# A change to a kernel

A Trainium2 kernel in Tile. Each change is traced through the code before it is run; then its result is given, and at the end why.

## The inputs

The reference program's inputs, by name, type and shape:

~~~text
x: float32 [6250, 160]
src: int32 [100000]
dst: int32 [100000]
edge_attr_10: float32 [100000, 10]
edge_attr_12: float32 [100000, 12]
edge_attr_3: float32 [100000, 3]
edge_attr_4: float32 [100000, 4]
edge_attr_64: float32 [100000, 64]
edge_attr_8: float32 [100000, 8]
node_vec1: float32 [6250, 1]
node_vec1_n2: float32 [6250, 1]
node_vec1_n3: float32 [6250, 1]
L0_gnn_W_sc0: float32 [64, 64]
L0_gnn_W_sc1: float32 [32, 32]
L0_gnn_W_l1_0: float32 [64, 64]
L0_gnn_W_l1_1: float32 [32, 32]
L0_gnn_W_fc1: float32 [12, 100]
L0_gnn_W_fc2: float32 [100, 192]
L0_gnn_W_l2_0: float32 [96, 64]
L0_gnn_W_l2_1: float32 [96, 32]
L1_gnn_Ws_sc_a: float32 [64, 64]
L1_gnn_Wv_sc_a: float32 [32, 32]
L1_gnn_Ws_sc_c: float32 [64, 64]
L1_gnn_Wv_sc_c: float32 [32, 32]
L1_gnn_Ws_l1_a: float32 [64, 64]
L1_gnn_Wv_l1_a: float32 [32, 32]
L1_gnn_Ws_l1_c: float32 [64, 64]
L1_gnn_Wv_l1_c: float32 [32, 32]
L1_gnn_W_fc1: float32 [10, 100]
L1_gnn_W_fc2: float32 [100, 192]
L1_gnn_Ws_l2_a: float32 [96, 96]
L1_gnn_Wv_l2_a: float32 [96, 96]
L1_gnn_Ws_l2_c: float32 [96, 96]
L1_gnn_Wv_l2_c: float32 [96, 96]
L1_gnn_Ws_l3: float32 [96, 64]
L1_gnn_Wv_l3: float32 [96, 32]
L2_gnn_W_skip0: float32 [64, 96]
L2_gnn_W_skip1: float32 [32, 32]
L2_gnn_W_nl0: float32 [64, 64]
L2_gnn_W_nl1: float32 [32, 32]
L2_gnn_W_fc1: float32 [64, 64]
L2_gnn_W_fc2: float32 [64, 224]
L2_gnn_W_out_s: float32 [96, 96]
L2_gnn_W_out_v: float32 [128, 32]
L3_gnn_sc_w0: float32 [64, 64]
L3_gnn_sc_w1: float32 [32, 32]
L3_gnn_lin1_w0: float32 [64, 64]
L3_gnn_lin1_w1: float32 [32, 32]
L3_gnn_fc_w1: float32 [8, 64]
L3_gnn_fc_w2: float32 [64, 192]
L3_gnn_lin2_w0: float32 [96, 64]
L3_gnn_lin2_w1: float32 [96, 32]
L3_gnn_lin3_w: float32 [96, 1]
~~~

## The kernel

This version passes the check below. Parts that the changes do not touch are left out, as marked.

~~~python
import math
from contextlib import ExitStack
import numpy as np
import concourse.bass as bass
import concourse.tile as tile
from concourse import mybir
from concourse._compat import with_exitstack
from concourse.bass import ds
F32 = mybir.dt.float32
BF16 = mybir.dt.bfloat16
I32 = mybir.dt.int32
AF = mybir.ActivationFunctionType
# ... lines 13 to 18 left out
P = 128
NT = (N + P - 1) // P
NB = 7
JM = E // P
JR = E - JM * P
JC = JM + 1
SC = 11
NCHUNK = JM // SC
T = 832
CH = 8
G = 4
# ... lines 30 to 35 left out
C_X = math.cos(math.pi / 8)
I3 = 1.0 / math.sqrt(3.0)
LAYERS = (
# ... lines 39 to 43 left out
BN = 120
BK = (N + BN - 1) // BN
LASTN = N - (BK - 1) * BN
S = 16
LASTS = 2
EP = E + S * P
EVERY, LO, UP = slice(None), slice(0, 64), slice(64, 96)
@with_exitstack
def general(ctx: ExitStack, tc: tile.TileContext, a: dict, out: bass.AP, x_raw):
    nc = tc.nc
    const = ctx.enter_context(tc.tile_pool(name="g_const", bufs=1))
    dram = ctx.enter_context(tc.tile_pool(name="g_dram", bufs=1, space=DRAM))
# ... lines 56 to 58 left out
    skip = {li: dram.tile([NT // NB, P, NB, w], F32, name=f"g_skip{li}") for li, w in ((2, 192), (3, 160))}
# ... lines 60 to 75 left out
        st = stat.tile([P, 6], F32, name="bst")
# ... lines 77 to 108 left out
    for b in range(NT // NB):
        t0, t1 = b * NB, min((b + 1) * NB, NT - 1)
# ... lines 111 to 116 left out
    before = srt.tile([P, P], F32, name="before")
    nc.vector.tensor_scalar(before, jp, 0.0, None, op0=ALU.is_gt)
# ... lines 119 to 125 left out
    def sort(key, row, loc, base, tag):
# ... lines 127 to 155 left out
        past = srt.tile([NT - 1, T], F32, name="past")
        nc.vector.tensor_scalar(past, tile_no[: NT - 1, :], ends_c[: NT - 1, :], None, op0=ALU.is_ge)
        pb = srt_ps.tile([1, 2, 512], F32, name="ps_base")
        for s in range(2):
            nc.tensor.matmul(pb[:, s, : T // 2], lhsT=ones[: NT - 1, 0:1],
                             rhs=past[:, s * T // 2 : (s + 1) * T // 2], start=True, stop=True)
        width = 96 + 3 * (LAYERS[0]["mv"] if tag == "dst" else LAYERS[2]["mv"])
        nc.vector.tensor_scalar(base.rearrange("p (s t) -> p s t", s=2), pb[:, :, : T // 2],
# ... lines 164 to 174 left out
        slot = hi
        nc.vector.tensor_copy(slot, pos)
        nc.vector.tensor_scalar(row, slot, 10, 10, op0=ALU.arith_shift_right,
                                op1=ALU.logical_shift_left)
        part = srt.tile([P, JC], I32, name="part")
        nc.vector.tensor_scalar(part, slot, P - 1, 3, op0=ALU.bitwise_and,
                                op1=ALU.logical_shift_left)
        nc.vector.tensor_tensor(row, row, part, ALU.bitwise_or)
        nc.vector.tensor_scalar(part, slot, 7, CH - 1, op0=ALU.arith_shift_right,
                                op1=ALU.bitwise_and)
        nc.vector.tensor_tensor(row, row, part, ALU.bitwise_or)
    def scatter(rec, rec_in, width, row, idx, loc, i_idx, i_loc, tag, extra=None):
        for c in range(NCHUNK + 1):
            j0, n, rows = (c * SC, SC, P) if c < NCHUNK else (JM, 1, JR)
# ... lines 189 to 192 left out
            else:
                nc.sync.dma_start(st[:rows, 0:1, :], rec_in[JM * P : E, :].rearrange(
                    "(p j) c -> p j c", j=1))
            nc.scalar.copy(st[:rows, :n, i_idx].bitcast(I32), idx[:rows, j0 : j0 + n])
            nc.scalar.copy(st[:rows, :n, i_loc], loc[:rows, j0 : j0 + n])
            if extra is not None:
                extra(st, rows, j0, n)
            for j in range(n):
                d = nc.gpsimd.indirect_dma_start(
                    out=rec, out_offset=bass.IndirectOffsetOnAxis(
                        ap=row[:rows, j0 + j : j0 + j + 1], axis=0),
                    in_=st[:rows, j, :], in_offset=None)
                tc.declare_no_dep(d.ins, group=tag, reason="each edge has a row of its own")
                tc.add_to_no_dep_group(tag, d.ins)
                yield
    with tc.tile_pool(name="g_srt1", bufs=1) as srt1:
# ... lines 209 to 211 left out
        for _ in scatter(rec1, a["rec1"], R1, row1, key_src, loc1, IDX1, LOC1, "rec1"):
            pass
# ... lines 214 to 222 left out
    nc.vector.tensor_mul(rhat, rhat, rn[:, :, None].to_broadcast([P, JC, 3]))
    sort_stack.close()
    def unit_vectors(st, rows, j0, n):
        nc.scalar.copy(st[:rows, :n, 0:3], rhat[:rows, j0 : j0 + n, :])
        nc.scalar.copy(st[:rows, :n, 3:5], rhat[:rows, j0 : j0 + n, 0:2])
    rec2_writes = scatter(rec2, a["rec2"], R2, row2, key_dst, loc2, IDX2, LOC2, "rec2", unit_vectors)
    wp = ctx.enter_context(tc.tile_pool(name="g_weights", bufs=1))
    every, lo, up = slice(None), slice(0, 64), slice(64, 96)
    def weight(li, name, *scales):
        w = a[f"L{li}_{name}"]
        t = wp.tile(list(w.shape), F32, name=f"g_w_{name}")
# ... lines 234 to 237 left out
    def weights_in(li):
        if li == 0:
            return (weight(0, "as", (every, slice(0, 64), 1 / 8), (every, slice(64, 128), C_S / 8)),
                    weight(0, "av", (every, slice(0, 96), 32 ** -0.5),
                           (every, slice(96, 192), C_S * 32 ** -0.5)))
        if li == 1:
            return (weight(1, "as", (every, slice(128, 256), C_S)),
                    weight(1, "av", (every, slice(192, 384), C_S)))
# ... lines 246 to 250 left out
        if li in (0, 3):
# ... lines 252 to 254 left out
    def weights_out(li):
        if li == 0:
            f = C_X * 96 ** -0.5 * 8 ** -0.5
            return (weight(0, "os", (lo, every, f), (up, every, f * I3)),
                    weight(0, "ov", (every, every, f)))
        if li == 1:
            return (weight(1, "os", (every, every, C_X)), weight(1, "ov", (every, every, C_X)),
                    weight(1, "ms", (lo, every, 1 / 4), (up, every, I3 / 4)),
                    weight(1, "mv", (every, every, 1 / 4)))
        if li == 2:
            return (weight(2, "os", (every, every, 1 / 32)),
                    weight(2, "ov", (lo, every, 3 ** 0.5 / 32), (up, every, 1 / 32),
                           (slice(96, 128), every, 1.5 ** 0.5 / 32)))
        f, g = 96 ** -0.5 / 4, 0.1 * 96 ** -0.5 / 4
        angle = slice(64, 65)
        return (weight(3, "os", (lo, lo, f), (up, lo, f * I3), (lo, angle, g), (up, angle, g * I3)),
                weight(3, "ov", (every, every, f)))
# ... lines 272 to 275 left out
    def nodes_in(li, b, w, wk, pp):
        TW = LAYERS[li]["tw"]
        as_, av_ = w
        bt = slice(b * NB, (b + 1) * NB)
# ... lines 280 to 283 left out
        tb = wk.tile([P, NB, TW], F32, name="tb")
        SW = {2: 192, 3: 160}.get(li)
        sk = wk.tile([P, NB, SW], F32, name="sk") if SW else None
        for i in range(NB):
# ... lines 288 to 303 left out
            if li == 1:
# ... lines 305 to 308 left out
                nc.scalar.activation(tb[:, i, :], pa[:, 0, :160], AF.Copy, scale=attr(0, t))
# ... lines 310 to 316 left out
            mix(pa, 0, 64, 0, TW - 64, 0)
            sw = as_.shape[1] - 64
            mix(pa, TW, sw, 64, 96, TW - 64)
            own = pa[:, TW : TW + sw + 96]
            if li == 2:
                nc.scalar.copy(tb[:, i, :], pa[:, :TW])
                nc.vector.tensor_copy(sk[:, i, :], own)
                continue
            nc.scalar.activation(tb[:, i, :], pa[:, :TW], AF.Copy, scale=attr(0, t))
            if li == 0:
                nc.vector.scalar_tensor_tensor(xt, own, attr(0, t), xt, op0=ALU.mult, op1=ALU.add)
            else:
                nc.vector.tensor_scalar(sk[:, i, :], own, attr(0, t), None, op0=ALU.mult)
        nc.sync.dma_start(batch(table[li], b), tb)
        if sk is not None:
            nc.sync.dma_start(skip[li][b], sk)
    def edges(li, acc, filler):
        cfg = LAYERS[li]
        K, H, W, per, MV, TW = (cfg[k] for k in ("k", "h", "w", "per", "mv", "tw"))
        AW = 96 + 3 * MV
# ... lines 337 to 339 left out
        es = ExitStack()
        lp = es.enter_context(tc.tile_pool(name=f"g_ld{li}", bufs=3))
        wk = es.enter_context(tc.tile_pool(name=f"g_edge{li}", bufs=2))
        p_t = es.enter_context(tc.tile_pool(name=f"g_p_t{li}", bufs=1, space=PSUM))
        p_w = es.enter_context(tc.tile_pool(name=f"g_p_w{li}", bufs=2, space=PSUM))
        def part_a(c, half, rt, fc):
            g0 = half * G
            ge = lp.tile([P, G, TW], F32, name="ge")
            for g in range(G):
                nc.gpsimd.indirect_dma_start(
                    out=ge[:, g, :], out_offset=None, in_=table[li],
                    in_offset=bass.IndirectOffsetOnAxis(
                        ap=rt[:, g0 + g, i_idx : i_idx + 1].bitcast(I32), axis=0))
# ... lines 353 to 357 left out
            nc.scalar.copy(ft, pf)
# ... lines 359 to 365 left out
            pw = p_w.tile([P, G, 256], F32, name="pw")
            for g in range(G):
                nc.tensor.matmul(pw[:, g, :W], lhsT=hh[:, g, :], rhs=w2, start=True, stop=True)
            return c, g0, rt, ge, pw
        def part_b(c, g0, rt, ge, pw):
            gs = slice(g0, g0 + G)
            oh = wk.tile([P, G, P], F32, name="oh")
            nc.vector.tensor_tensor(oh, iota1[:, None, :].to_broadcast([P, G, P]),
                                    rt[:, gs, i_loc : i_loc + 1].to_broadcast([P, G, P]),
                                    ALU.is_equal)
            msg = wk.tile([P, G, AW], F32, name="msg")
            mvec = msg[:, :, 96:].rearrange("p g (c m) -> p g c m", c=3)
            e0 = ge[:, :, 0:64]
            e1 = ge[:, :, 64:160].rearrange("p g (c u) -> p g c u", c=3)
            y0 = None if li == 2 else rt[:, gs, 0:1]
            yv = rt[:, gs, 0:3] if li == 2 else rt[:, gs, 1:4]
            yv32 = yv[:, :, :, None].to_broadcast([P, G, 3, 32])
            tt = nc.vector.tensor_tensor
            t1 = wk.tile([P, G, 2, 64], F32, name="t1")
            if li == 2:
                tt(msg[:, :, 0:64], pw[:, :, 0:64], e0, ALU.mult)
                tt(t1[:, :, 1, :], pw[:, :, 64:128], e0, ALU.mult)
            else:
                tt(t1, pw[:, :, 0:128].rearrange("p g (k u) -> p g k u", k=2),
                   e0[:, :, None, :].to_broadcast([P, G, 2, 64]), ALU.mult)
                tt(msg[:, :, 0:64], t1[:, :, 0, :], y0.to_broadcast([P, G, 64]), ALU.mult)
            tt(mvec[:, :, :, 0:64], t1[:, :, 1:2, :].to_broadcast([P, G, 3, 64]),
               yv[:, :, :, None].to_broadcast([P, G, 3, 64]), ALU.mult)
            pr = wk.tile([P, G, 3, 32], F32, name="pr")
            tt(pr, e1, yv32, ALU.mult)
            dot = wk.tile([P, G, 32], F32, name="dot")
            nc.vector.tensor_reduce(dot, pr.rearrange("p g c u -> p g u c"), AX.X, ALU.add)
            tt(msg[:, :, 64:96], pw[:, :, 160:192], dot, ALU.mult)
            if li == 2:
                tt(mvec[:, :, :, 64:96], e1, pw[:, :, None, 128:160].to_broadcast([P, G, 3, 32]),
                   ALU.mult)
                e5 = ge[:, :, 64:224].rearrange("p g (c u) -> p g c u", c=5)
                y5 = rt[:, gs, 0:5]
                cr = wk.tile([P, G, 3, 32], F32, name="cr")
                tt(cr, e5[:, :, 1:4, :], y5[:, :, 2:5, None].to_broadcast([P, G, 3, 32]), ALU.mult)
                tt(pr, e5[:, :, 2:5, :], y5[:, :, 1:4, None].to_broadcast([P, G, 3, 32]), ALU.mult)
                tt(cr, cr, pr, ALU.subtract)
                tt(mvec[:, :, :, 96:128], cr, pw[:, :, None, 192:224].to_broadcast([P, G, 3, 32]),
                   ALU.mult)
            else:
                wy = wk.tile([P, G, 32], F32, name="wy")
                tt(wy, pw[:, :, 128:160], y0.to_broadcast([P, G, 32]), ALU.mult)
                tt(mvec[:, :, :, 64:96], e1, wy[:, :, None, :].to_broadcast([P, G, 3, 32]), ALU.mult)
            t0 = c * CH + g0
            _, at = nc.values_load_multi_w_load_instructions(
                base[0:1, t0 : t0 + G], engines=[mybir.EngineType.DVE], min_val=0,
                max_val=(NT - 1) * AW,
                skip_runtime_bounds_check_because="a count of at most NT - 1 bucket ends, times AW")
            for g in range(G):
                pg = p_t.tile([P, AW], F32, name="pg", bufs=2)
                nc.tensor.matmul(pg, lhsT=oh[:, g, :], rhs=msg[:, g, :], start=True, stop=True)
                s = acc[:, ds(at[g], AW)]
                nc.vector.tensor_add(s, s, pg)
        pending = None
        for c in range(T // CH):
            rt = lp.tile([P, CH, width], F32, name="rt")
            nc.sync.dma_start(rt, rec[c * CH * P : (c + 1) * CH * P, :].rearrange(
                "(p g) c -> p g c", g=CH))
            fc = wk.tile([P, CH * K], F32, name="fc")
            nc.scalar.copy(fc.rearrange("p (g k) -> p g k", g=CH),
                           rt[:, :, cfg["fe"] : cfg["fe"] + K])
            for half in range(CH // G):
                got = part_a(c, half, rt, fc)
                if pending is not None:
                    part_b(*pending)
                pending = got
                filler()
        part_b(*pending)
        es.close()
# ... lines 440 to 443 left out
    def nodes_out(li, b, acc, w, wk, pp):
        MV = LAYERS[li]["mv"]
        AW = 96 + 3 * MV
        sk = None
        if li >= 2:
            sk = wk.tile([P, NB, 192 if li == 2 else 160], F32, name="sk_out")
            nc.sync.dma_start(sk, skip[li][b])
# ... lines 451 to 453 left out
        for i in range(NB):
            t = b * NB + i
            nk, deep = (2, 1) if li == 1 else (1, 2)
# ... lines 457 to 462 left out
            pt = pp.tile([MV, 4, nk, P], F32, name="pt_out", bufs=deep)
            for k in range(4):
                rows = 96 if k == 0 else MV
                o = t * AW + (0 if k == 0 else 96 + (k - 1) * MV)
                if li == 1:
                    nc.tensor.matmul(pt[:, k], lhsT=acc[:, o : o + rows], rhs=dg, start=True, stop=True)
                else:
                    nc.tensor.transpose(pt[:rows, k, 0, :], acc[:, o : o + rows], ident)
            at = wk.tile([MV, 4, nk, P], F32, name="at")
            if MV > 96:
                nc.scalar.copy(at[:96, 0:1], pt[:96, 0:1])
                nc.scalar.copy(at[:, 1:4], pt[:, 1:4])
            else:
                nc.scalar.copy(at, pt)
# ... lines 477 to 503 left out
            if li == 2:
                os_ = wk.tile([P, 192], F32, name="os_")
                nc.vector.tensor_add(os_, po[:, :192], sk[:, i, :])
# ... lines 507 to 510 left out
                nc.vector.tensor_mul(vec3(gv[:, 64:]), natural(os_[:, 96:]),
                                     sg[:, 64:96, None].to_broadcast([P, 32, 3]))
# ... lines 513 to 523 left out
        mid = float(np.float32(two_pi - hi))
# ... lines 525 to 535 left out
        pi = float(np.nextafter(np.float32(math.pi), np.float32(0)))
# ... lines 537 to 540 left out
        for k, part in enumerate((sk, conv)):
            nc.vector.tensor_mul(part, part, cs[:, k].to_broadcast([P, NB, 160]))
# ... lines 543 to 549 left out
    def no_filler():
        pass
    def rec2_filler():
        for _ in range(2):
            next(rec2_writes, None)
    acc, acc_width, acc_stack = None, 0, ExitStack()
    for li in range(5):
        with tc.tile_pool(name=f"g_nodes{li}", bufs=2) as wk, \
                tc.tile_pool(name=f"g_nodes_ps{li}", bufs=2, space=PSUM) as pp:
            w_out = weights_out(li - 1) if li > 0 else None
            w_in = weights_in(li) if li < 4 else None
            for b in range(NT // NB):
                if li > 0:
                    nodes_out(li - 1, b, acc, w_out, wk, pp)
# ... lines 564 to 568 left out
        if width != acc_width:
# ... lines 570 to 572 left out
            pool = acc_stack.enter_context(tc.tile_pool(name=f"g_acc{li}", bufs=1, side="right"))
            acc, acc_width = pool.tile([P, width], F32, name="acc"), width
        cut = width // 2 if li > 0 else width
        nc.vector.memset(acc[:, :cut], 0.0)
        if cut < width:
            nc.gpsimd.memset(acc[:, cut:], 0.0)
        edges(li, acc, rec2_filler if li < 2 else no_filler)
        if li == 1:
            for _ in rec2_writes:
                pass
    acc_stack.close()
@with_exitstack
def gnn_kernel(ctx: ExitStack, tc: tile.TileContext, a: dict, out: bass.AP):
    nc = tc.nc
    shared = ctx.enter_context(tc.tile_pool(name="shared", bufs=1))
    dram = ctx.enter_context(tc.tile_pool(name="dram", bufs=1, space=DRAM))
# ... lines 589 to 591 left out
    with tc.If(irregular != 0) as arms:
        general(tc, a, out, x_raw)
    with arms.Else():
        f.layers()
class Fast:
# ... lines 597 to 603 stand in the diff
        self.skip = {li: dram.tile([BK, BN, w], F32, name=f"skip{li}") for li, w in ((2, 192), (3, 160))}
    def prologue(self):
        nc, tc, a, sh = self.nc, self.tc, self.a, self.shared
        jp = sh.tile([P, P], I32, name="jp")
        nc.gpsimd.iota(jp, pattern=[[1, P]], base=0, channel_multiplier=-1)
        self.ident = sh.tile([P, P], F32, name="ident")
        nc.vector.tensor_scalar(self.ident, jp, 0.0, None, op0=ALU.is_equal)
        self.before = sh.tile([P, P], F32, name="before")
        nc.vector.tensor_scalar(self.before, jp, 0.0, None, op0=ALU.is_gt)
# ... lines 613 to 625 left out
        es = ExitStack()
        pro = es.enter_context(tc.tile_pool(name="pro", bufs=1))
        pro_ps = es.enter_context(tc.tile_pool(name="pro_ps", bufs=1, space=PSUM))
# ... lines 629 to 640 left out
        step = 9
        for b in range(0, BK - 1, step):
            b1 = min(b + step, BK - 1)
# ... lines 644 to 656 left out
        for i, name in enumerate(("dst", "src")):
# ... lines 658 to 660 left out
            for b in range(BK):
                hit = pro.tile([P, JC], BF16, name="hit", bufs=4)
                nc.vector.tensor_scalar(hit, ids[name], float(b), None, op0=ALU.is_equal)
                if name == "src":
                    junk = pro.tile([P, JC], BF16, name="junk", bufs=2)
                    nc.scalar.activation(junk, hit, AF.Copy, accum_out=count[:, b : b + 1])
# ... lines 667 to 697 left out
        nc.vector.scalar_tensor_tensor(self.off, ends, -1.0, po[:, 0, :], op0=ALU.add, op1=ALU.add)
        with tc.tile_pool(name="nodes0", bufs=2) as wk, \
                tc.tile_pool(name="nodes0_ps", bufs=4, space=PSUM) as pp:
            w = self.weights_in(0, wk)
            live = []
# ... lines 703 to 709 stand in the diff
    def weight(self, pool, li, name, *scales):
        w = self.a[f"L{li}_{name}"]
        t = pool.tile(list(w.shape), F32, name=f"w{li}_{name}")
        self.nc.sync.dma_start(t, w)
        for r, c, f in scales:
            self.nc.vector.tensor_scalar(t[r, c], t[r, c], f, None, op0=ALU.mult)
        return t
    def weights_in(self, li, p):
        w, q = self.weight, 32 ** -0.5
        if li == 0:
            return (w(p, 0, "as", (EVERY, slice(0, 64), 1 / 8), (EVERY, slice(64, 128), C_S / 8)),
                    w(p, 0, "av", (EVERY, slice(0, 96), q), (EVERY, slice(96, 192), C_S * q)))
        if li == 1:
            return (w(p, 1, "as", (EVERY, slice(128, 256), C_S)),
                    w(p, 1, "av", (EVERY, slice(192, 384), C_S)))
        if li == 2:
            return w(p, 2, "as"), w(p, 2, "av")
        return w(p, 3, "as", (EVERY, EVERY, 1 / 8)), w(p, 3, "av", (EVERY, EVERY, q))
    def weights_edge(self, li, p):
# ... lines 729 to 731 left out
        both = ((EVERY, EVERY, k ** -0.5),), ((EVERY, EVERY, h ** -0.5),)
        s1, s2 = both if li in (0, 3) else ((), ())
        w1, w2 = self.a[f"L{li}_w1r"], self.weight(p, li, "w2y", *s2)
        t = p.tile([P, h], F32, name=f"w{li}_w1r")
        for r in range(4):
            self.nc.sync.dma_start(t[32 * r : 32 * r + k, :], w1)
        for r in range(4):
            for rows, c, f in s1:
                q = slice(32 * r, 32 * r + k)
                self.nc.vector.tensor_scalar(t[q, c], t[q, c], f, None, op0=ALU.mult)
# ... lines 742 to 750 stand in the diff
                first, last = w(p, 1, f"m{n}t"), w(p, 1, f"o{n}")
                ps = pp.tile([96, 2 * width], F32, name="ps_w", tag="node")
                for k in range(2):
# ... lines 754 to 771 stand in the diff
        ve.tensor_scalar(s.bitcast(I32), v.bitcast(I32), 1, None, op0=ALU.arith_shift_right)
        ve.tensor_scalar(y.bitcast(I32), s.bitcast(I32), -1.0, float(0x5F3759DF), op0=ALU.mult, op1=ALU.add)
        ve.tensor_scalar(h, v, -0.5, None, op0=ALU.mult)
        one = y.shape[-1] == 1
        for _ in range(3):
# ... lines 777 to 784 left out
    def nodes_in(self, li, b, w, wk, pp):
        nc = self.nc
        TW = LAYERS[li]["tw"]
        as_, av_ = w
        xt = self.x[:BN, b, :]
        st = wk.tile([BN, 6], F32, name="bst")
# ... lines 791 to 803 stand in the diff
        if nk == 2:
# ... lines 805 to 824 stand in the diff
            rows = 64 if row == 0 else 96
# ... lines 826 to 832 stand in the diff
        if li in (0, 3):
            nc.scalar.activation(tb, pa[:, :TW], AF.Copy, scale=z)
# ... lines 835 to 852 stand in the diff
        xt = self.x[:BN, b, :]
# ... lines 854 to 887 stand in the diff
        if li < 2:
            if li == 1:
                am = wk.tile([BN, 2], F32, name="am")
                nc.vector.tensor_scalar(am, self.nvec[:BN, 0:2, b], self.attr(2, b), None, op0=ALU.mult)
            pv = po[:, v0 : v0 + 3 * nv].rearrange("p (c k w) -> p k w c", c=3, k=nk)
            for k in range(nk):
# ... lines 894 to 920 stand in the diff
        nc.vector.tensor_scalar(turns, ang, 1 / two_pi, None, op0=ALU.mult)
        nc.vector.tensor_scalar(turns, turns, 12582912.0, None, op0=ALU.add)
        nc.vector.tensor_scalar(turns, turns, 12582912.0, None, op0=ALU.subtract)
        for part in (hi, mid, two_pi - hi - mid):
            nc.vector.scalar_tensor_tensor(ang, turns, -part, ang, op0=ALU.mult, op1=ALU.add)
        red = wk.tile([BN, 2], F32, name="red")
        nc.vector.tensor_scalar(red[:, 0:1], ang, math.pi / 2, None, op0=ALU.add)
        nc.vector.tensor_scalar(turns, red[:, 0:1], math.pi, -two_pi, op0=ALU.is_gt, op1=ALU.mult)
        nc.vector.tensor_add(red[:, 0:1], red[:, 0:1], turns)
        nc.vector.tensor_copy(red[:, 1:2], ang)
        pi = float(np.nextafter(np.float32(math.pi), np.float32(0)))
# ... lines 932 to 943 stand in the diff
        nc.vector.memset(pos, 0.0)
        for b in range(BK):
            hit = wk.tile([P, JC], BF16, name="hit2", bufs=2)
            nc.vector.tensor_scalar(hit, self.src_b, float(b), None, op0=ALU.is_equal)
# ... lines 948 to 950 left out
            yield
            nc.vector.tensor_mul(cum, cum, hit)
            nc.vector.tensor_add(pos, pos, cum)
            yield
        nc.vector.tensor_copy(row, pos)
        yield
    def scatter(self, wk, row, key_dst, src_f, rhat):
# ... lines 958 to 960 left out
        def stage(c):
            j0, n, rows = chunks[c]
            st = wk.tile([P, SC, R2], F32, name="st", bufs=4)
            if rows == P:
                nc.sync.dma_start(st, a["rec2"][0 : JM * P, :].rearrange(
                    "(p j) c -> p j c", j=JM)[:, j0 : j0 + n, :])
            else:
                nc.sync.dma_start(st[:rows, 0:1, :], a["rec2"][JM * P : E, :].rearrange(
                    "(p j) c -> p j c", j=1))
            staged.append(st)
        for c, (j0, n, rows) in enumerate(chunks):
            while len(staged) < min(c + 3, len(chunks)):
                stage(len(staged))
            st, js = staged[c], slice(j0, j0 + n)
            nc.scalar.copy(st[:rows, :n, IDX2].bitcast(I32), key_dst[:rows, js])
            nc.scalar.copy(st[:rows, :n, LOC2], src_f[:rows, js])
            nc.scalar.copy(st[:rows, :n, 0:3], rhat[:rows, js, :])
            nc.scalar.copy(st[:rows, :n, 3:5], rhat[:rows, js, 0:2])
            yield
            for j in range(n):
                d = nc.gpsimd.indirect_dma_start(
                    out=self.rec2, out_offset=bass.IndirectOffsetOnAxis(
                        ap=row[:rows, j0 + j : j0 + j + 1], axis=0),
                    in_=st[:rows, j, :], in_offset=None)
                tc.declare_no_dep(d.ins, group="rec2", reason="each edge has a row of its own")
                tc.add_to_no_dep_group("rec2", d.ins)
                yield
    def sort_by_source(self, wk):
# ... lines 989 to 1005 left out
        yield
        nc.scalar.copy(src_f, row)
        nc.vector.tensor_mul(sq, rhat, rhat)
        nc.vector.tensor_reduce(n2, sq, AX.X, ALU.add)
        yield
        rn = sq[:, :, 0]
        self.inv_sqrt(rn, n2, sq[:, :, 1], sq[:, :, 2])
        nc.vector.tensor_mul(rhat, rhat, rn[:, :, None].to_broadcast([P, JC, 3]))
        yield
        yield from self.positions(wk, row)
        self.sorted_now = True
        yield from self.scatter(wk, row, key_dst, src_f, rhat)
    def layers(self):
        tc, nc = self.tc, self.nc
        es = ExitStack()
        wp = es.enter_context(tc.tile_pool(name="weights", bufs=1))
        sort_stack = ExitStack()
# ... lines 1023 to 1030 stand in the diff
                    pass
                sort_stack.close()
            self.edges(li, wp)
        es.close()
    def filler(self, li):
        if li < 2:
            for _ in range(3 if self.sorted_now else 2):
                next(self.sort, None)
    def edges(self, li, wp):
        nc, tc = self.nc, self.tc
        cfg = LAYERS[li]
        K, H, W, MV, TW = (cfg[k] for k in ("k", "h", "w", "mv", "tw"))
        AW = 96 + 3 * MV
        two = li == 2
        es = ExitStack()
        ld = es.enter_context(tc.tile_pool(name=f"ld{li}", bufs=4))
        gp = es.enter_context(tc.tile_pool(name=f"ge{li}", bufs=8))
        wk = es.enter_context(tc.tile_pool(name=f"edge{li}", bufs=2))
        nk = es.enter_context(tc.tile_pool(name=f"node{li}", bufs=1))
        p_w = es.enter_context(tc.tile_pool(name=f"p_w{li}", bufs=2, space=PSUM))
        p_h = es.enter_context(tc.tile_pool(name=f"p_h{li}", bufs=1, space=PSUM))
        p_g = es.enter_context(tc.tile_pool(name=f"p_g{li}", bufs=1, space=PSUM))
        p_n = es.enter_context(tc.tile_pool(name=f"p_n{li}", bufs=1, space=PSUM))
# ... lines 1054 to 1056 left out
        tt = nc.vector.tensor_tensor
        def slots(b):
            return S if b < BK - 1 else LASTS
        groups = [(b, g) for b in range(BK) for g in range(0, slots(b), G)]
        data, hid, gath, pws = {}, {}, {}, {}
        starts = self.start2 if two else self.start1
        def load(b):
            s = slots(b)
            at = nc.values_load(starts[0:1, b : b + 1], engines=[mybir.EngineType.SP], min_val=0, max_val=E,
                                skip_runtime_bounds_check_because="a count of edges, of which there are E")
            if two:
                rt = ld.tile([P, S, R2], F32, name="rt")
                nc.sync.dma_start(rt[:, :s, :], self.rec2[ds(at, s * P), :].rearrange("(p s) c -> p s c", s=s))
                loc = ld.tile([P, S], F32, name="loc")
                nc.vector.tensor_scalar(loc[:, :s], rt[:, :s, LOC2], float(-BN * b), None, op0=ALU.add)
                data[b] = rt, None, loc
                return
            rt = ld.tile([P, S, 8], F32, name="rt")
            nc.sync.dma_start(rt[:, :s, :], self.a["rec0"][ds(at, s * P), :].rearrange("(p s) c -> p s c", s=s))
# ... lines 1076 to 1080 left out
            nc.vector.tensor_scalar(loc[:, :s], rt[:, :s, 5].bitcast(I32), float(-BN * b), None, op0=ALU.add)
            data[b] = rt, ft, loc
        def hidden(b, half):
            s, (_, ft, _) = slots(b), data[b]
# ... lines 1085 to 1091 left out
            for r in range(two_q):
                q = slice(32 * (2 * half + r), 32 * (2 * half + r) + K)
# ... lines 1094 to 1097 left out
        def transposed(b, g):
            rt, _, _ = data[b]
            n = min(G, slots(b))
            fc = wk.tile([P, G, 64], F32, name="fc")
            nc.scalar.copy(fc[:, :n], rt[:, g : g + n, FE2 : FE2 + 64])
# ... lines 1103 to 1107 left out
            nc.scalar.copy(ft[:, : n // 2], pf[:, : n // 2])
            hid[b, g] = ft
        def hidden2(b, g):
            ft = hid.pop((b, g))
            n = min(G, slots(b))
# ... lines 1113 to 1119 left out
        def gather(b, g):
            rt, _, _ = data[b]
            ge = gp.tile([P, G, TW], F32, name="ge")
            for k in range(min(G, slots(b))):
                idx = rt[:, g + k, IDX2 : IDX2 + 1] if two else rt[:, g + k, 4:5]
# ... lines 1125 to 1127 left out
            gath[b, g] = ge
        def edge_weights(b, g):
            n = min(G, slots(b))
            rt = data[b][0]
            pw = p_w.tile([P, G, 256], F32, name="pw")
# ... lines 1133 to 1173 stand in the diff
                e5 = ge[:, :, 64:224].rearrange("p g (c u) -> p g c u", c=5)
                y5 = rt[:, gs, 0:5]
                cr = wk.tile([P, G, 3, 32], F32, name="cr")[:, :n]
                tt(cr, e5[:, :, 1:4, :], y5[:, :, 2:5, None].to_broadcast([P, n, 3, 32]), ALU.mult)
# ... lines 1178 to 1191 stand in the diff
                yield from self.nodes_in(li + 1, b, w_in, nk, p_n)
        AHEAD = 6
        live, pg = [], None
        loaded = 0
        def prepare(i):
# ... lines 1197 to 1200 left out
            while loaded < min(b + 2, BK):
# ... lines 1202 to 1206 left out
        if two:
# ... lines 1208 to 1214 left out
        for i, (b, g) in enumerate(groups):
            prepare(i + AHEAD)
            if g == 0:
                pg = p_g.tile([BN, AW], F32, name="pg")
            if two and i + 2 < len(groups):
                transposed(*groups[i + 2])
            if not two and b + 1 < BK:
                for r in {0: (0,), 8: (1,)}.get(g, ()):
                    hidden(b + 1, r)
            if i + 1 < len(groups):
# ... lines 1225 to 1240 stand in the diff
    k = np.zeros((u, 3, n, len(copies)) if last else (u, 3, len(copies), n), w.dtype)
    for i, c in enumerate(copies):
        if last:
            k[:, c, :, i] = w
        else:
            k[:, c, i, :] = w
    return k.reshape(u * 3, len(copies) * n)
def _on_tiles(w, per):
    k, h = w.shape
    d = np.zeros((per, k, per, h), w.dtype)
# ... lines 1251 to 1253 left out
def _layout(inputs):
    i = {k: np.asarray(v) for k, v in inputs.items()}
    a = {"x": i["x"], "src": i["src"], "dst": i["dst"], "ea3": i["edge_attr_3"]}
    blank = np.zeros((E, 2), np.float32)
    a["rec1"] = np.concatenate([i["edge_attr_4"], i["edge_attr_12"], i["edge_attr_10"],
                                i["edge_attr_8"], blank], axis=1)
    a["rec2"] = np.concatenate([i["edge_attr_3"], blank, i["edge_attr_64"], blank, blank[:, :1]], axis=1)
    nv = np.zeros((3, NT * P), np.float32)
# ... lines 1262 to 1264 left out
    def w(li, name):
        return i[f"L{li}_gnn_{name}"]
    def cols(*ws):
        return np.concatenate(ws, axis=1)
    oc, on = _on_components, lambda m: _on_components(m, last=True)
    a["L0_as"] = cols(w(0, "W_l1_0"), w(0, "W_sc0"))
    a["L0_av"] = cols(oc(w(0, "W_l1_1")), on(w(0, "W_sc1")))
    a["L0_os"], a["L0_ov"] = w(0, "W_l2_0"), w(0, "W_l2_1")
    a["L1_as"] = cols(w(1, "Ws_l1_a"), w(1, "Ws_l1_c"), w(1, "Ws_sc_a"), w(1, "Ws_sc_c"))
    a["L1_av"] = cols(oc(w(1, "Wv_l1_a")), oc(w(1, "Wv_l1_c")), on(w(1, "Wv_sc_a")), on(w(1, "Wv_sc_c")))
    a["L1_ms"] = cols(w(1, "Ws_l2_a"), w(1, "Ws_l2_c"))
    a["L1_mv"] = cols(w(1, "Wv_l2_a"), w(1, "Wv_l2_c"))
    a["L1_os"], a["L1_ov"] = w(1, "Ws_l3"), w(1, "Wv_l3")
    a["L2_as"] = cols(w(2, "W_nl0"), w(2, "W_skip0"))
    a["L2_av"] = cols(oc(w(2, "W_nl1"), (0, 1, 2, 0, 1)), oc(w(2, "W_skip1")))
    a["L2_os"], a["L2_ov"] = w(2, "W_out_s"), w(2, "W_out_v")
    a["L3_as"] = cols(w(3, "lin1_w0"), w(3, "sc_w0"))
    a["L3_av"] = cols(oc(w(3, "lin1_w1")), on(w(3, "sc_w1")))
    a["L3_os"] = cols(w(3, "lin2_w0"), w(3, "lin3_w"))
    a["L3_ov"] = w(3, "lin2_w1")
    for li, (f1, f2) in enumerate((("W_fc1", "W_fc2"),) * 3 + (("fc_w1", "fc_w2"),)):
        a[f"L{li}_w1"] = _on_tiles(w(li, f1), LAYERS[li]["per"])
        a[f"L{li}_w2"] = w(li, f2)
    nb = np.zeros((3, BK * BN), np.float32)
    nb[:, :N] = nv[:, :N]
    a["nvec_b"] = nb.reshape(3, BK, BN).transpose(2, 0, 1)
    rec0 = np.zeros((EP, 8), np.float32)
    rec0[:E, 0:4] = i["edge_attr_4"]
    rec0.view(np.int32)[:E, 4] = i["src"]
    rec0.view(np.int32)[:E, 5] = i["dst"]
    rec0.view(np.int32)[E:, 5] = 1 << 20
    a["rec0"] = rec0
    for li, name in ((0, "edge_attr_12"), (1, "edge_attr_10"), (3, "edge_attr_8")):
        ft = np.zeros((LAYERS[li]["k"], EP), np.float32)
        ft[:, :E] = i[name].T
        a[f"ft{li}"] = ft
    for li, f1, f2 in ((0, "W_fc1", "W_fc2"), (1, "W_fc1", "W_fc2"), (3, "fc_w1", "fc_w2")):
# ... lines 1302 to 1308 stand in the diff
    import concourse.bacc as _bacc
    from concourse.bass_utils import run_bass_kernel_spmd as _run
    nc = _bacc.Bacc("TRN2", target_bir_lowering=False, num_devices=1)
    arrays, args = {}, {}
# ... lines 1313 to 1321 left out
~~~

## The check

Each version is built for the chip and then run in the instruction-level simulator with its race detector on. The run must end, and the outputs must be finite and agree with the reference within bounds. A version can fail by a data race, a semaphore race, a deadlock, NaN or inf, wrong values, a read of memory that it has not written, or a refusal by the build. The simulator fills memory that was never written with NaN and refuses most reads of bytes that still belong to an earlier tile. Tile gives a tile its slot at its first write; tiles of one tag take their slots in the order in which the code first writes them, while other ready work may be reordered; a deadlock over slots is found when the kernel is built.

## Change 1, to the kernel above

~~~diff
--- before.py
+++ after.py
@@ -597,7 +597,7 @@
     def __init__(self, tc, a, out, shared, dram, x_raw):
         self.tc, self.nc, self.a, self.out = tc, tc.nc, a, out
         self.shared = shared
-        self.delay = 0
+        self.held = False
         self.x = x_raw.rearrange("p (t d) -> p t d", d=160)
         self.rec2 = dram.tile([EP, R2], F32, name="rec2")
         self.table = [dram.tile([BK * BN, c["tw"]], F32, name=f"table{i}") for i, c in enumerate(LAYERS)]
@@ -703,7 +703,7 @@
             for b in range(BK + 4):
                 if b < BK:
                     live.append(self.nodes_in(0, b, w, wk, pp))
-                live = [g for g in live if not any(next(g, True) for _ in range(3))]
+                live = [g for g in live if not any(next(g, None) is None for _ in range(3))]
         es.close()
         return nc.values_load(flag[0:1, 0:1], min_val=0, max_val=1 << 24,
                               skip_runtime_bounds_check_because="a count of edges and buckets")
@@ -742,9 +742,11 @@
         return t, w2
     def weights_out(self, li, p, pp):
         w = self.weight
+        def scalars(c, f):
+            return [(slice(r, r + 32), c, f * (I3 if r == 0 else 1.0)) for r in (0, 32, 64)]
         if li == 0:
             f = C_X * 96 ** -0.5 * 8 ** -0.5
-            return (w(p, 0, "os", (LO, EVERY, f), (UP, EVERY, f * I3)), w(p, 0, "ov", (EVERY, EVERY, f)))
+            return (w(p, 0, "osr", *scalars(EVERY, f)), w(p, 0, "ov", (EVERY, EVERY, f)))
         if li == 1:
             got = []
             for n, width in (("s", 64), ("v", 32)):
@@ -754,18 +756,18 @@
                     self.nc.tensor.matmul(ps[:, k * width : (k + 1) * width], lhsT=first[:, k * 96 : (k + 1) * 96],
                                           rhs=last, start=True, stop=True)
                 t = p.tile([96, 2 * width], F32, name=f"w1_{n}")
-                rows = ((LO, C_X / 4), (UP, C_X * I3 / 4)) if n == "s" else ((EVERY, C_X / 4),)
-                for r, f in rows:
+                rows = scalars(EVERY, C_X / 4) if n == "s" else ((EVERY, EVERY, C_X / 4),)
+                for r, _, f in rows:
                     self.nc.vector.tensor_scalar(t[r, :], ps[r, :], f, None, op0=ALU.mult)
                 got.append(t)
             return tuple(got)
         if li == 2:
-            return (w(p, 2, "os", (EVERY, EVERY, 1 / 32)),
+            return (w(p, 2, "osr", (EVERY, EVERY, 1 / 32)),
                     w(p, 2, "ov", (LO, EVERY, 3 ** 0.5 / 32), (UP, EVERY, 1 / 32),
                       (slice(96, 128), EVERY, 1.5 ** 0.5 / 32)))
         f, g = 96 ** -0.5 / 4, 0.1 * 96 ** -0.5 / 4
         angle = slice(64, 65)
-        return (w(p, 3, "os", (LO, LO, f), (UP, LO, f * I3), (LO, angle, g), (UP, angle, g * I3)),
+        return (w(p, 3, "osr", *scalars(LO, f), *scalars(angle, g)),
                 w(p, 3, "ov", (EVERY, EVERY, f)))
     def inv_sqrt(self, y, v, s, h):
         ve = self.nc.vector
@@ -791,13 +793,11 @@
         mv = wk.tile([BN, 2], F32, name="mv")
         nc.vector.bn_stats(st, xt)
         nc.vector.bn_aggr(mv, st)
-        yield
         v = wk.tile([BN, 4], F32, name="rstd")
         nc.vector.tensor_scalar(mv[:, 1:2], mv[:, 1:2], 1e-5, None, op0=ALU.add)
         r = v[:, 0:1]
         self.inv_sqrt(r, mv[:, 1:2], v[:, 1:2], v[:, 3:4])
         nc.vector.tensor_scalar(v[:, 2:3], mv[:, 0:1], r, -1.0, op0=ALU.mult, op1=ALU.mult)
-        yield
         hn = wk.tile([BN, 160], F32, name="hn")
         nc.scalar.activation(hn, xt, AF.Relu, bias=v[:, 2:3], scale=r)
         nk = 2 if li == 1 else 1
@@ -805,20 +805,26 @@
             hk = wk.tile([BN, 2, 160], F32, name="hk")
             for k in range(2):
                 nc.scalar.activation(hk[:, k, :], hn, AF.Copy, scale=self.attr(k, b))
-        for _ in range(self.delay + 1):
-            yield
+        yield "late"
+        while self.held:
+            yield "slot"
+        self.held = True
         pt = pp.tile([96, nk, 2, BN], F32, name="pt_in", tag="node")
         for k in range(nk):
             h = hk[:, k, :] if nk == 2 else hn
             nc.tensor.transpose(pt[:64, k, 0, :], h[:, :64], self.ident[:BN, :BN])
             nc.tensor.transpose(pt[:, k, 1, :], h[:, 64:], self.ident[:BN, :BN])
-            yield
+            if k < nk - 1:
+                yield "slot"
         ht = wk.tile([96, nk, 2, BN], F32, name="ht")
         nc.scalar.copy(ht[:64, :, 0, :], pt[:64, :, 0, :])
         nc.scalar.copy(ht[:, :, 1, :], pt[:, :, 1, :])
-        for _ in range(self.delay):
-            yield
+        self.held = False
+        yield "group"
         sw = as_.shape[1] // nk - 64
+        while self.held:
+            yield "slot"
+        self.held = True
         pa = pp.tile([BN, TW + sw + 96], F32, name="pa", tag="node")
         for o, n, s0, row, m in ((0, 64, 0, 0, as_), (64, TW - 64, 0, 1, av_),
                                  (TW, sw, 64 * nk, 0, as_), (TW + sw, 96, (TW - 64) * nk, 1, av_)):
@@ -826,7 +832,8 @@
             for k in range(nk):
                 nc.tensor.matmul(pa[:, o : o + n], lhsT=ht[:rows, k, row, :],
                                  rhs=m[:, s0 + k * n : s0 + (k + 1) * n], start=k == 0, stop=k == nk - 1)
-                yield
+            if o < TW + sw:
+                yield "slot"
         tb = wk.tile([BN, TW], F32, name="tb")
         own = pa[:, TW:]
         z = self.attr(0, b)
@@ -835,18 +842,21 @@
         else:
             nc.scalar.copy(tb, pa[:, :TW])
         nc.sync.dma_start(self.table[li][b * BN : (b + 1) * BN, :], tb)
+        if li >= 2:
+            sk = wk.tile([BN, sw + 96], F32, name="sk")
+            if li == 2:
+                nc.scalar.copy(sk, own)
+            else:
+                nc.scalar.activation(sk, own, AF.Copy, scale=z)
+            nc.sync.dma_start(self.skip[li][b], sk)
+            self.held = False
+            return
+        yield "vector"
         if li == 0:
             nc.vector.scalar_tensor_tensor(xt, own, z, xt, op0=ALU.mult, op1=ALU.add)
-        elif li == 1:
+        else:
             nc.vector.tensor_add(xt, xt, own)
-        else:
-            sk = wk.tile([BN, sw + 96], F32, name="sk")
-            if li == 2:
-                nc.vector.tensor_copy(sk, own)
-            else:
-                nc.vector.tensor_scalar(sk, own, z, None, op0=ALU.mult)
-            nc.sync.dma_start(self.skip[li][b], sk)
-        yield
+        self.held = False
     def nodes_out(self, li, b, acc, w, wk, pp):
         nc = self.nc
         MV = LAYERS[li]["mv"]
@@ -854,34 +864,39 @@
         if li >= 2:
             sk = wk.tile([BN, 192 if li == 2 else 160], F32, name="sk_out")
             nc.sync.dma_start(sk, self.skip[li][b])
+        while self.held:
+            yield "slot"
+        self.held = True
         pt = pp.tile([MV, 4, BN], F32, name="pt_out", tag="node")
         for k in range(4):
-            rows, o = (96, 0) if k == 0 else (MV, 96 + (k - 1) * MV)
+            rows, o = (96, 3 * MV) if k == 0 else (MV, (k - 1) * MV)
             nc.tensor.transpose(pt[:rows, k, :], acc[:, o : o + rows], self.ident[:BN, :BN])
-            if k % 2:
-                yield
+            if k == 1 and li != 2:
+                yield "slot"
         at = wk.tile([MV, 4, BN], F32, name="at")
         if MV > 96:
             nc.scalar.copy(at[:96, 0:1], pt[:96, 0:1])
             nc.scalar.copy(at[:, 1:4], pt[:, 1:4])
         else:
             nc.scalar.copy(at, pt)
-        for _ in range(self.delay):
-            yield
+        self.held = False
+        yield "late" if li == 2 else "group"
         nk = 2 if li == 1 else 1
         v0 = 96 if li == 2 else 64 * nk
         nv = 32 * nk
+        while self.held:
+            yield "slot"
+        self.held = True
         po = pp.tile([BN, v0 + 3 * nv + 1], F32, name="po", tag="node")
         nc.tensor.matmul(po[:, :v0], lhsT=at[:96, 0, :], rhs=w[0][:, :v0], start=True, stop=True)
-        yield
         for c in range(3):
             nc.tensor.matmul(po[:, v0 + nv * c : v0 + nv * (c + 1)], lhsT=at[:, 1 + c, :], rhs=w[1],
                              start=True, stop=True)
-            if c < 2:
-                yield
+            if c == 0:
+                yield "slot"
         if li == 3:
             nc.tensor.matmul(po[:, 160:161], lhsT=at[:, 0, :], rhs=w[0][:, 64:65], start=True, stop=True)
-        yield
+        yield "vector"
         vec = lambda v: v.rearrange("p (w c) -> p w c", c=3)
         xs, xv = xt[:, :64], vec(xt[:, 64:])
         z = self.attr(0, b)
@@ -894,27 +909,28 @@
                 f = am[:, k : k + 1] if nk == 2 else z
                 nc.vector.scalar_tensor_tensor(xs, po[:, 64 * k : 64 * k + 64], f, xs, op0=ALU.mult, op1=ALU.add)
                 nc.vector.scalar_tensor_tensor(xv, pv[:, k], f, xv, op0=ALU.mult, op1=ALU.add)
-            yield
+            self.held = False
             return
         natural = lambda v: v.rearrange("p (c w) -> p w c", c=3)
         if li == 2:
             os_ = wk.tile([BN, 192], F32, name="os_")
             nc.vector.tensor_add(os_, po[:, :192], sk)
+            self.held = False
             sg = wk.tile([BN, 96], F32, name="sg")
             nc.scalar.activation(sg, os_[:, :96], AF.Sigmoid)
-            yield
+            yield "vector"
             gv = wk.tile([BN, 160], F32, name="gv")
             nc.vector.tensor_mul(gv[:, :64], os_[:, :64], sg[:, :64])
             nc.vector.tensor_mul(vec(gv[:, 64:]), natural(os_[:, 96:]),
                                  sg[:, 64:96, None].to_broadcast([BN, 32, 3]))
             nc.vector.tensor_add(xt, xt, gv)
-            yield
             return
         conv = wk.tile([BN, 160], F32, name="conv")
         ang = wk.tile([BN, 1], F32, name="ang")
         nc.vector.tensor_scalar(ang, po[:, 160:161], z, None, op0=ALU.mult)
         nc.vector.tensor_scalar(conv[:, :64], po[:, :64], z, None, op0=ALU.mult)
         nc.vector.tensor_scalar(vec(conv[:, 64:]), natural(po[:, 64:160]), z, None, op0=ALU.mult)
+        self.held = False
         two_pi, hi = 2 * math.pi, 6.28125
         mid = float(np.float32(two_pi - hi))
         turns = wk.tile([BN, 1], F32, name="turns")
@@ -932,12 +948,11 @@
         nc.vector.tensor_scalar(red, red, pi, -pi, op0=ALU.min, op1=ALU.max)
         cs = wk.tile([BN, 2], F32, name="cs")
         nc.scalar.activation(cs, red, AF.Sin)
-        yield
+        yield "vector"
         for k, part in enumerate((sk, conv)):
             nc.vector.scalar_tensor_tensor(xt, part, cs[:, k : k + 1], xt, op0=ALU.mult, op1=ALU.add)
         rows = BN if b < BK - 1 else LASTN
         nc.sync.dma_start(self.out[b * BN : b * BN + rows, :], xt[:rows])
-        yield
     def positions(self, wk, row):
         nc = self.nc
         pos = wk.tile([P, JC], F32, name="pos")
@@ -1023,8 +1038,8 @@
         srt = sort_stack.enter_context(tc.tile_pool(name="sort", bufs=1, side="right"))
         self.sorted_now = False
         self.sort = self.sort_by_source(srt)
-        self.delay = 2
-        es.enter_context(tc.manual_schedule(engines={mybir.EngineType.PE}))
+        es.enter_context(tc.manual_schedule(engines={
+            mybir.EngineType.PE, mybir.EngineType.DVE, mybir.EngineType.Activation}))
         for li in range(4):
             if li == 2:
                 for _ in self.sort:
@@ -1133,41 +1148,40 @@
             for k in range(n):
                 hh = hid[b, g][:, k % 2, k // 2, :] if two else hid[b][:, g + k, :]
                 nc.tensor.matmul(pw[:, k, :W], lhsT=hh, rhs=w2, start=True, stop=True)
-                if k % 2:
-                    step()
-            wy = None
             if not two:
-                wy = wk.tile([P, G, 96], F32, name="wy")
+                ws = wk.tile([P, G, 192], F32, name="ws")
                 for k in range(n):
-                    nc.scalar.activation(wy[:, k, :], pw[:, k, 0:96], AF.Copy, scale=rt[:, g + k, 0:1])
-            pws[b, g] = pw, wy
-        def messages(b, g, pg):
+                    nc.scalar.activation(ws[:, k, 0:96], pw[:, k, 0:96], AF.Copy, scale=rt[:, g + k, 0:1])
+                nc.scalar.copy(ws[:, :n, 96:192], pw[:, :n, 96:192])
+                pw = ws
+            pws[b, g] = pw
+        def messages(b, g):
             n = min(G, slots(b))
             rt, _, loc = data[b]
-            pw, wy = pws.pop((b, g))
+            pw = pws.pop((b, g))[:, :n]
             ge = gath.pop((b, g))[:, :n]
-            pw = pw[:, :n]
             gs = slice(g, g + n)
             oh = wk.tile([P, G, BN], F32, name="oh", bufs=3)
             tt(oh[:, :n], self.iota[:, None, :].to_broadcast([P, n, BN]),
                loc[:, gs, None].to_broadcast([P, n, BN]), ALU.is_equal)
-            msg = wk.tile([P, G, AW], F32, name="msg", bufs=3)[:, :n]
-            mvec = msg[:, :, 96:].rearrange("p g (c m) -> p g c m", c=3)
+            msg = wk.tile([P, G, AW + 64], F32, name="msg", bufs=3)[:, :n]
+            mvec = msg[:, :, 0 : 3 * MV].rearrange("p g (c m) -> p g c m", c=3)
             e0 = ge[:, :, 0:64]
             e1 = ge[:, :, 64:160].rearrange("p g (c u) -> p g c u", c=3)
             yv = rt[:, gs, 0:3] if two else rt[:, gs, 1:4]
-            t1 = wk.tile([P, G, 64], F32, name="t1")[:, :n]
+            t1 = msg[:, :, AW : AW + 64]
             pr = wk.tile([P, G, 3, 32], F32, name="pr")[:, :n]
             dot = wk.tile([P, G, 32], F32, name="dot")[:, :n]
             by3 = lambda v, u: v[:, :, None, :].to_broadcast([P, n, 3, u])
             y32 = yv[:, :, :, None].to_broadcast([P, n, 3, 32])
-            w0, w1_, w3, wv = ((pw[:, :, 0:64], pw[:, :, 64:128], pw[:, :, 160:192], pw[:, :, 128:160]) if two
-                               else (wy[:, :n, 0:64], pw[:, :, 96:160], pw[:, :, 160:192], wy[:, :n, 64:96]))
+            wv = pw[:, :, 128:160] if two else pw[:, :, 64:96]
             tt(pr, e1, y32, ALU.mult)
             nc.vector.tensor_reduce(dot, pr.rearrange("p g c u -> p g u c"), AX.X, ALU.add)
-            tt(t1, w1_, e0, ALU.mult)
-            tt(msg[:, :, 64:96], w3, dot, ALU.mult)
-            tt(msg[:, :, 0:64], w0, e0, ALU.mult)
+            w01 = pw[:, :, 0:128] if two else pw
+            w01 = w01.rearrange("p g (k u) -> p g k u", k=2)[:, :, :, 0:64]
+            tt(msg[:, :, AW - 64 : AW + 64].rearrange("p g (k u) -> p g k u", k=2), w01,
+               e0[:, :, None, :].to_broadcast([P, n, 2, 64]), ALU.mult)
+            tt(msg[:, :, 3 * MV : 3 * MV + 32], pw[:, :, 160:192], dot, ALU.mult)
             tt(mvec[:, :, :, 0:64], by3(t1, 64), yv[:, :, :, None].to_broadcast([P, n, 3, 64]), ALU.mult)
             tt(mvec[:, :, :, 64:96], e1, by3(wv, 32), ALU.mult)
             if two:
@@ -1178,14 +1192,23 @@
                 tt(pr, e5[:, :, 2:5, :], y5[:, :, 1:4, None].to_broadcast([P, n, 3, 32]), ALU.mult)
                 tt(cr, cr, pr, ALU.subtract)
                 tt(mvec[:, :, :, 96:128], cr, by3(pw[:, :, 192:224], 32), ALU.mult)
-            for k in range(n):
-                nc.tensor.matmul(pg, lhsT=oh[:, k, :], rhs=msg[:, k, :], start=g + k == 0,
+            return oh, msg
+        def sums(b, g, pg, oh, msg):
+            for k in range(min(G, slots(b))):
+                nc.tensor.matmul(pg, lhsT=oh[:, k, :], rhs=msg[:, k, :AW], start=g + k == 0,
                                  stop=g + k == slots(b) - 1)
-                step()
-        def step():
-            for _ in range(2 if len(live) > 1 else 1):
-                if live and next(live[0], True):
-                    live.pop(0)
+                go_on("slot", *(("late",) if k >= 2 else ()))
+        def go_on(*where):
+            for n in list(live):
+                if n[1] in where:
+                    n[1] = next(n[0], None)
+                    if n[1] is None:
+                        live.remove(n)
+        def next_group():
+            go_on("vector")
+            for n in live:
+                if n[1] == "group":
+                    n[1] = "slot"
         def nodes(b, acc):
             yield from self.nodes_out(li, b, acc, w_out, nk, p_n)
             if li < 3:
@@ -1225,16 +1248,19 @@
                 edge_weights(*groups[i + 1])
             if two and i + 2 < len(groups):
                 hidden2(*groups[i + 2])
-            messages(b, g, pg)
+            got = messages(b, g)
+            next_group()
+            sums(b, g, pg, *got)
             if g + G >= slots(b):
                 acc = wk.tile([BN, AW], F32, name="acc")
                 nc.scalar.copy(acc, pg)
-                live.append(nodes(b, acc))
+                live.append([nodes(b, acc), "group"])
                 data.pop(b - 1, None)
             self.filler(li)
-        for n in live:
-            for _ in n:
-                pass
+        while live:
+            next_group()
+            for _ in range(4):
+                go_on("slot", "late")
         es.close()
 def _on_components(w, copies=(0, 1, 2), last=False):
     u, n = w.shape
@@ -1302,7 +1328,10 @@
         a[f"L{li}_w1r"] = w(li, f1)
         v = w(li, f2)
         a[f"L{li}_w2y"] = cols(v[:, 0:64], v[:, 128:160], v[:, 64:128], v[:, 160:192])
-    a["L1_mst"] = cols(w(1, "Ws_l2_a").T, w(1, "Ws_l2_c").T)
+    turned = lambda m: np.concatenate([m[64:], m[:64]])
+    a["L1_mst"] = cols(turned(w(1, "Ws_l2_a")).T, turned(w(1, "Ws_l2_c")).T)
+    for li in (0, 2, 3):
+        a[f"L{li}_osr"] = turned(a[f"L{li}_os"])
     a["L1_mvt"] = cols(w(1, "Wv_l2_a").T, w(1, "Wv_l2_c").T)
     return {k: np.ascontiguousarray(v) for k, v in a.items()}
 def kernel(**inputs):
~~~

### Trace

1. Hunks in order.
 - `self.delay` becomes `self.held`.
 - The prologue loop now treats a generator's None as its end.
 - `weights_out` reads new arrays `osr`, scaled in 32-row pieces by `scalars` in layers 0 and 3.
 - `nodes_in` and `nodes_out` yield labels and take the PSUM tag "node" under `held`. Scalar columns of `acc` move to `3 * MV`. `sk` moves from VectorE to ScalarE.
 - `manual_schedule` now covers PE, DVE and Activation.
 - `edge_weights` copies all of `pw` to SBUF tile `ws` when not `two`. `msg` grows by 64 columns, and `t1` becomes its tail.
 - `sums`, `go_on` and `next_group` replace `step`, and the drain loop changes.
 - `_layout` adds `turned`, `osr` and a turned `L1_mst`.

2. Prologue: do all generators end within `BK + 4` trips? Unobstructed, layer 0 takes seven nexts: "late", "group", three "slot" (o = 0, 64, TW, all below `TW + sw`), "vector", end.
 - Generator 0: trip 1 gives late, group, slot with `held` True. Trip 2 gives slot, slot, vector. Trip 3 ends it and clears `held`.
 - Generator 1 starts in trip 2 (late, slot, slot). In trip 3, after generator 0 ends, it does group, slot, slot. In trip 4 it does slot, vector, end.
 - Each later one ends one trip after its predecessor, so zero-based generator b ends in trip b + 3 and the last in trip `BK + 2`.

 The loop covers that, and `held` is False afterwards. Generator 3 writes `hn` in trip 4 after generator 1 has ended, which suits `bufs=2`.

3. Message columns. `mvec` is columns 0 to 3·MV. `w3*dot` goes to 3·MV..3·MV+32. The pair product goes to `AW - 64 : AW + 64`. AW − 64 = 3·MV + 32, so the pieces abut; `w0*e0` ends at AW and `w1*e0` fills the tail. `t1 = msg[:, :, AW : AW + 64]` is written by that pair instruction before `by3(t1, 64)` reads it. For MV = 128, `mvec[..., 96:128]` is written in the `two` branch. The matmul reads `:AW`, all of it written; for the last bucket n = 2, and `sums` also runs two trips.

4. Weight columns. In `ws`, 0:96 is scaled by `rt[..., 0:1]` and 96:192 is a plain copy. `w2y` is ordered w0, wv, w1, w3 at 0, 64, 96, 160. `rearrange` with k = 2 on 192 gives halves at 0 and 96, whose first 64 columns are w0 and w1. wv at 64:96 and w3 at 160:192 match. For `two`, halves of 128 give 0:64 and 64:128, the columns of the removed lines.

5. Does the rotation reach the output weights? The scalar block is now [32 dot rows, 64 plain rows]. `turned` puts `m[64:]` first. `scalars` gives `I3` only to rows 0..31 and 1.0 to starts 32 and 64. That equals the old UP and LO factors. Layer 1 turns `Ws_l2` before transposing, so the product's rows are turned as well, and the `ps` rows get the same pieces. Layer 3 scales LO columns and the angle column separately. `nodes_out` transposes 96 columns at `3 * MV` and vectors at `(k - 1) * MV`. `general` still uses the unturned `os` and `ms`. How names become kernel inputs is left out.

6. Three engines now keep code order, and `p_n` and the `node` pool have one slot per tag. Can a tile be first written before the old one's last reader in code?
 Layers 0 and 1, bucket of four groups, generator state "group":
 - A1: k0 transposes 0,1; k1 transposes 2,3, `at`, release, "group".
 - A2: k0 `po` part, k1 rest, "vector".
 - A3: `po` is read and released, then `nodes_in` up to "late"; k2 transposes (for nk = 2, k2 and k3), `ht`, release, "group".
 - A4: four `pa` pieces on k0..k3, `tb`. Layer 1 finishes here through `sk`. Layer 0 waits at "vector" and ends in the next `next_group`, before its successor's first transpose.

 Layer 2: `pt` at A1 k0, `po` at k2 and k3, add at A2, gate and `nodes_in` at A3, `pa` at A4. Layer 3 ends at the A4 "vector". So generators do not overlap in full buckets.

7. The last bucket has one group with two trips, so generator X (BK−2) and Y (BK−1) do overlap in the drain.
 - Layer 0: round 1 X does `po`, Y spins on "slot". Round 2 X releases, then does "late" and `pt_in` by go 2; Y then takes the slot, and writes `at` after X's `po` matmuls. Round 3 X holds `pa` for four goes. Round 4 X's last read precedes Y's `po`.
 - Layer 2: in round 3 X reads `os_` and `sg` in its gate before Y, later in `live`, writes them. In round 4 Y writes `hn` after X's transposes; Y's `pt_in` follows X's `sk` read.
 - Layer 3: X's final read of `conv` and `cs` is in round 3; Y writes them in round 4.

 `held` is cleared after the last PSUM reader in every branch, so the "node" slot follows code order. The drain terminates.

8. One exception: Y's `nc.sync.dma_start(sk, ...)` stands in code before X's last read of `sk_out`, with one slot. Is there a cycle? The DMA is on SP, outside the manual set, and waits for X's DVE read. That read needs X's own `po`, X's earlier DMA and, for layer 3, X's `Sin`. On PE, ACT and DVE nothing before it needs Y's `sk`, whose first reader comes after X's. The DMA only waits.

9. Other rotations under fixed order. `ws` and `pw` of i+1 reuse the slots of i−1, whose readers were in `messages` i−1. `ge`: i to i+6 is seven of eight. `msg` and `oh` have three slots and are used at once. ScalarE may read PSUM, and Tile orders engines within a bank. The Trainium skill has VectorE and ScalarE reading PSUM at any dtype, and these are fp32. The 32-row slices start at 0, 32 and 64 with input and output alike.

10. Space: `ws` adds 2 × 1536 B, `msg` 3 × 1024 B, and `t1` frees 2 × 1024 B, so 4 KiB per partition; the total cannot be formed. PSUM shapes are unchanged. Whether an unprinted line still calls `step` is not visible; both printed callers were removed.

11. Weighing: no printed line yields a fault. The riskiest access is the single "node" slot under three fixed queues, closed by `self.held = False` after each last PSUM reader, with the drain counted in step 7. The forecast is a pass, with SBUF space and unseen lines as the remaining doubt.

Verdict before the run: it passes the check (chance of passing: 86 in 100).

### Result

The version passed the check.

## Why change 1 passed

A near version deadlocked:

~~~text
DeadlockException: Deadlock detected!
Tile pt_out_87943 (needed by I-87944, InstMatmult from kernel.py::860) is waiting for a slot of tag 'node' of pool 'p_n0' (bufs=1); all of that tag's slots are held by po_87940.
Tile rt_88578 (needed by I-88579, InstDMACopy from kernel.py::1070) is waiting for a slot of tag 'rt' (without tag= or offset=, a tile's tag is its name) of pool 'ld1' (bufs=4); all of that tag's slots are held by rt_88111, rt_88123, rt_88187, rt_88347.
[cut]
~~~

From that version to this one (the hunks that bear on the fault; 6 others are left out):

~~~diff
--- before.py
+++ after.py
@@ -598,4 +598,5 @@
         self.tc, self.nc, self.a, self.out = tc, tc.nc, a, out
         self.shared = shared
+        self.held = False
         self.x = x_raw.rearrange("p (t d) -> p t d", d=160)
         self.rec2 = dram.tile([EP, R2], F32, name="rec2")
@@ -855,4 +865,7 @@
             sk = wk.tile([BN, 192 if li == 2 else 160], F32, name="sk_out")
             nc.sync.dma_start(sk, self.skip[li][b])
+        while self.held:
+            yield "slot"
+        self.held = True
         pt = pp.tile([MV, 4, BN], F32, name="pt_out", tag="node")
         for k in range(4):
@@ -867,8 +880,12 @@
         else:
             nc.scalar.copy(at, pt)
+        self.held = False
         yield "late" if li == 2 else "group"
         nk = 2 if li == 1 else 1
         v0 = 96 if li == 2 else 64 * nk
         nv = 32 * nk
+        while self.held:
+            yield "slot"
+        self.held = True
         po = pp.tile([BN, v0 + 3 * nv + 1], F32, name="po", tag="node")
         nc.tensor.matmul(po[:, :v0], lhsT=at[:96, 0, :], rhs=w[0][:, :v0], start=True, stop=True)
@@ -893,4 +910,5 @@
                 nc.vector.scalar_tensor_tensor(xs, po[:, 64 * k : 64 * k + 64], f, xs, op0=ALU.mult, op1=ALU.add)
                 nc.vector.scalar_tensor_tensor(xv, pv[:, k], f, xv, op0=ALU.mult, op1=ALU.add)
+            self.held = False
             return
         natural = lambda v: v.rearrange("p (c w) -> p w c", c=3)
~~~

It could most easily have broken in the drain of layer 0. The last bucket has one group of two trips, so generator X (`BK - 2`) has only transposed and copied to `at`. Both generators then become "slot", and in one `go_on` X writes two matmuls of `po` and Y comes to `pt_out`. Tag "node" of `p_n0` has one slot, and PE is in `manual_schedule`.

Without `held`, Y's transpose precedes X's remaining `po` matmuls on PE. It waits for the slot of `po`, which frees only after VectorE reads those later matmuls: a cycle. The message shows it: `pt_out_87943`, needed by I-87944, waits while `po_87940` holds the slot. The two ids between fit X's first two matmuls. That the pair is X and Y of the drain is read from this, since the message names tiles, not buckets. The wait of `rt_88578` is likely a consequence.

Here `self.held = True` before `po` makes Y spin at `while self.held: yield "slot"`, at least until `self.held = False` after the last `scalar_tensor_tensor` on `po`. One of the two deciding rules, that a tile takes its slot at its first write in code order, is stated in the check, and the message shows it at work; the other is that `manual_schedule` keeps PE in code order, so that Y's waiting transpose holds up X's remaining `po` matmuls.

On a chip. No chip run of this version is shown, and a pass in the simulator leaves that open.

The trace in hindsight. Step 7 decided it: it ran the two-trip last bucket into the drain and found "Round 1 X does `po`, Y spins on "slot"", the very place where the near version stuck. One detail of step 9 is off: in the layers that have `ws`, the readers of `pw` are the ScalarE copies in `edge_weights`, not in `messages`; they come earlier, so its conclusion stands. Recounted: seven nexts in layer 0, ending in trip b + 3; `AW - 64` = 3·MV + 32; 2 × 1536 + 3 × 1024 − 2 × 1024 = 4096 bytes, for the layers that have `ws`. Step 7 runs layers 0, 2 and 3 by hand, not layer 1. Step 9's count of `ge` rests on left-out lines of `prepare`, and step 5 leaves the input names open. The pass settles the doubts over SBUF space and over an unseen call of `step`.

To carry over. When an engine is put in code order and interleaved generators share a one-slot PSUM tag, run the short last bucket and the drain by hand: the tag's next first write must come after every matmul that the last reader of the tile before it needs, and nothing before that reader on an engine in code order may need the new tile.
